# A change to a kernel

A Trainium2 kernel in raw Bass. Each change is traced through the code before it is run; then its result is given, and at the end why.

## The inputs

From the reference program:

~~~python
kernel_name = 'mk_macaron_d1_jaxref_r4_230e6f'
~~~

The reference program's inputs, by name, type and shape:

~~~text
L0_attn_X: float32 [1, 4096, 256]
L0_attn_Wq: float32 [256, 256]
L0_attn_Wk: float32 [256, 256]
L0_attn_Wv: float32 [256, 256]
L0_attn_Wo: float32 [256, 256]
L0_attn_We: float32 [32, 256]
L0_ffn_w_gate: float32 [704, 256]
L0_ffn_w_up: float32 [704, 256]
L0_ffn_w_down: float32 [256, 704]
~~~

## The kernel

This version passes the check below. Parts that the changes do not touch are left out, as marked.

~~~python
from contextlib import ExitStack, contextmanager
import numpy as np
import concourse.bass as bass
from concourse import mybir
F32 = mybir.dt.float32
F32R = mybir.dt.float32r
I32 = mybir.dt.int32
ALU = mybir.AluOpType
ACT = mybir.ActivationFunctionType
AX = mybir.AxisListType
P = 128
T = 4096
TT = T // P
D = 256
KD = D // P
H = 16
# ... lines 17 to 23 left out
QB = 512
NQB = T // QB
# ... lines 26 to 28 left out
HEADS = 2
STEPS = H // HEADS * NQB
# ... lines 31 to 56 left out
def has_next(b):
    return not isinstance(b, int) or b + 1 < NQB
# ... lines 59 to 71 left out
def weights_phase(nc, sem, weights, ident, x_all, x_in, stats, out_w):
    wg, wu, wd, wq, wk, wv, wo, we = weights
    with ExitStack() as ctx:
# ... lines 75 to 78 left out
        raw = [sb(f"raw{m}", [P, width]) for m, width in enumerate(WIDTH)]
        xn = [sb(f"w_xn{m}", [P, width]) for m, width in enumerate(WIDTH)]
        step_sb = [sb(f"w_step{m}", [P, width]) for m, width in enumerate(WIDTH)]
        scale_sb = [sb(f"w_scale{m}", [P, nb]) for m, nb in enumerate(NB)]
# ... lines 83 to 88 left out
        inv = [small_ps[:, n * 96:n * 96 + nb] for n, nb in enumerate(NB)]
# ... lines 90 to 95 left out
        X_LOADS = 4
# ... lines 97 to 102 left out
        for m, name in enumerate(["q", "k", "v", "o"]):
            turns = [(raw_attn[m][:, r, k * P:(k + 1) * P], P, k * D + r * P) for k in range(KD) for r in range(KD)]
            units.append((3 + m, turns, KD * D, out_w[name + "_hi"].rearrange("p a b -> p (a b)"), out_w[name + "_lo"].rearrange("p a b -> p (a b)")))
        turns = [(raw_e[:, k * P:(k + 1) * P], DE, k * DE) for k in range(KD)]
        units.append((7, turns, KD * DE, out_w["e_hi"][:, :, 0:DE], out_w["e_lo"][:, :, 0:DE]))
        def gate_up_units(m, tiles, col):
            for k in range(KD):
                turns = [(raw[m][:, t * D + k * P:t * D + (k + 1) * P], P, t * P) for t in range(tiles)]
                cols = slice(col, col + tiles * P)
                units.append((m, turns, tiles * P, out_w["gu_hi"][:, k, cols], out_w["gu_lo"][:, k, cols]))
        def down_units():
            for k in range(0, KI, 4):
                n = min(4, KI - k)
                turns = [(raw[2][:, r * IP + (k + j) * P:r * IP + (k + j + 1) * P], P, j * D + r * P) for j in range(n) for r in range(KD)]
                units.append((2, turns, n * D, out_w["d_hi"][:, k:k + n, :].rearrange("p a b -> p (a b)"), out_w["d_lo"][:, k:k + n, :].rearrange("p a b -> p (a b)")))
# ... lines 118 to 123 left out
        with nc.Block() as block:
            @block.sync
            def _(sp):
# ... lines 127 to 134 left out
                for c in range(X_LOADS):
                    tiles = slice(c * TT // X_LOADS, (c + 1) * TT // X_LOADS)
                    sp.dma_start(x_all[:, tiles, :], xv[:, tiles, :]).then_inc(x_loaded[c], 16)
            @block.gpsimd
            def _(pool):
                pool.memset(ident[:, :], 0.0).then_inc(ident_ready, 1)
                pool.wait_ge(ident_ready, 1)
                pool.affine_select(out=ident[:, :], in_=ident[:, :], compare_op=ALU.not_equal, fill=1.0,
                                   base=0, pattern=[[-1, P]], channel_multiplier=1).then_inc(ident_ready, 1)
# ... lines 144 to 162 left out
            def _(dve):
# ... lines 164 to 209 left out
            def _(pe):
                pe.wait_ge(ident_ready, 2)
                for u, (m, turns, *_) in enumerate(units):
                    if m < 2:
                        pe.wait_ge(w_back, m + 1)
                    elif m == 2:
# ... lines 216 to 224 left out
            def _(act):
                for m, w in enumerate([wq, wk, wv, wo]):
# ... lines 227 to 273 left out
def ffn_phase(nc, sem, tag, x_all, norm, ident, reload, w, out, saves, x_spill):
    stats, mean, var, tmp, rstd, root = norm
    with ExitStack() as ctx:
# ... lines 277 to 324 left out
        with nc.Block() as block:
            @block.sync
            def _(sp):
                if out is not None:
# ... lines 329 to 342 left out
            def _(pool):
# ... lines 344 to 366 left out
            def _(dve):
# ... lines 368 to 391 left out
                def statistics(t):
                    if out is None:
# ... lines 394 to 476 left out
                if out is None:
                    dve.wait_ge(stats_ready, TT)
            @block.scalar
            def _(act):
# ... lines 481 to 543 left out
            def _(pe):
# ... lines 545 to 561 left out
                def turn_h(t, n):
# ... lines 563 to 568 left out
                    elif not is_first(t):
# ... lines 570 to 582 left out
                if reload is not None:
# ... lines 584 to 620 left out
class Queries:
    COARSE = (3, 2)
    def __init__(self, sem, slots, late_slots, scratch):
        self.scratch = scratch
        take = iter([slots[:, n * QB:(n + 1) * QB] for n in range(slots.shape[1] // QB)] + late_slots)
        self.coarse = [[next(take) for _ in range(count)] for count in self.COARSE]
        self.cross = [next(take) for _ in range(2)]
# ... lines 628 to 631 left out
        self.coarse_loaded = [[sem(f"coarse_queries{head}_{n}") for n in range(count)] for head, count in enumerate(self.COARSE)]
        self.cross_loaded = [sem(f"cross_queries{n}") for n in range(2)]
        self.low_loaded = [[sem(f"low_queries{head}_{n}") for n in range(2)] for head in range(HEADS)]
# ... lines 635 to 651 left out
def head_of(s, head):
    return s // NQB * HEADS + head
def tokens(s):
    return slice(s % NQB * QB, (s % NQB + 1) * QB)
# ... lines 656 to 676 left out
def projection_phase(nc, sem, x_all, norm, ident, w, area, v_all, scratch, x_spilled, first, slots):
    stats, mean, var, tmp, rstd, root = norm
    with ExitStack() as ctx:
# ... lines 680 to 698 left out
        for b in range(NQB):
            OUT.append(OUT[-1] + len(PROD) + (len(V_BANKS) if b < NQB - KEPT else 0))
        def store(eng, b, slot, part):
            n, cols = b % 2, slice(b * QB, (b + 1) * QB)
            rows = (s_hi if part == "hi" else s_lo)[n][:, slot, :].bitcast(F32)
            if slot < 4:
                place = int((part == "lo") == (slot >= 2))
                dst = scratch["qk"[slot // 2]][slot % 2 * P:(slot % 2 + 1) * P, place, cols]
            else:
                place = int(part == "lo")
                dst, rows = scratch["c_key" if slot == 4 else "c_query"][place * DE:(place + 1) * DE, cols], rows[0:DE, :]
            eng.dma_start(dst, rows).then_inc(saved[n], 16)
        with nc.Block() as block:
            @block.gpsimd
            def _(pool):
                pool.memset(slots[:, :].bitcast(F32), 0.0).then_inc(slots_filled, 1)
                pool.memset(v_all[:, :, :, DK:DK + 1], 1.0).then_inc(slots_filled, 1)
            @block.sync
            def _(sp):
                def body(b, n):
                    for slot in range(NS):
                        sp.wait_ge(hi_ready, NS * b + slot + 1)
                        sp.wait_ge(lo_ready, NS * b + slot + 1)
                        if b < NQB - 1:
                            store(sp, b, slot, "hi")
                        store(sp, b, slot, "lo")
                def wait_for_block(b):
                    sp.wait_ge(saved[b % 2], 16 * SAVES * (b // 2 + 1))
                for b in range(NQB):
# ... lines 728 to 735 left out
                    elif b in (3, 5):
# ... lines 737 to 741 left out
                for n in range(2):
                    sp.wait_ge(saved[n], 16 * SAVES * NQB // 2)
                sp.wait_ge(x_spilled, 16 * TT)
            @block.vector
            def _(dve):
# ... lines 747 to 760 left out
                def body(b, n):
# ... lines 762 to 765 left out
                    for i, (bank, scale, slot) in enumerate(SPLITS):
# ... lines 767 to 769 left out
                        dve.scalar_tensor_tensor(out=s_lo[n][:, slot, :], in0=out_ps[:, bank, :], scalar=scale, in1=s_hi[n][:, slot, :].bitcast(F32),
# ... lines 771 to 773 left out
                for b in range(NQB):
                    body(b, b % 2)
            @block.scalar
            def _(act):
# ... lines 778 to 784 left out
                def body(b, n):
                    if b >= 2:
                        act.wait_ge(saved[n], 8 * SAVES * (b - n))
                    for i, (bank, scale, slot) in enumerate(SPLITS):
# ... lines 789 to 791 left out
                        if slot == 5:
                            act.wait_ge(lo_ready, NS * b + 5)
                        act.activation(s_hi[n][:, slot, :], out_ps[:, bank, :], ACT.Copy, scale=scale).then_inc(hi_ready, 1)
                        if b == NQB - 1:
                            act.wait_ge(hi_ready, NS * b + i + 1)
                            store(act, b, slot, "hi")
                    if b >= NQB - KEPT:
                        return
                    for v, bank in enumerate(V_BANKS):
                        act.wait_ge(out_ready, OUT[b] + len(PROD) + 1 + v)
                        for i in range(2):
                            last = act.activation(v_all[:, :, b * QT + 2 * v + i, 0:DK],
                                                  out_ps[:, bank, i * D:(i + 1) * D].rearrange("p (h i) -> p h i", h=H), ACT.Copy)
                        last.then_inc(v_copied, 1)
                x_hi(0, 0)
                for b in range(NQB):
                    body(b, b % 2)
            @block.tensor
            def _(pe):
                def turn(b):
                    pe.wait_ge(xh_ready, b + 1)
                    if not is_first(b):
                        pe.wait_ge(xlo_ready, b)
                    for k in range(KD):
                        for j in range(QT):
                            last = pe.transpose(xt_ps[:, k, j * P:(j + 1) * P], xh[:, j, k * P:(k + 1) * P], ident[:, :])
                    last.then_inc(xt_ready, 1)
                def body(b, n):
                    pe.wait_ge(xlo_ready, b + 1)
                    for name, col, bank in PROD:
                        if bank == NEXT_AFTER and has_next(b):
                            turn(b + 1)
                        if not is_first(b):
                            pe.wait_ge(lo_ready, NS * (b - 1) + SPLIT_BY[bank])
                            if bank == V_BANKS[1] and b <= NQB - KEPT:
                                pe.wait_ge(v_copied, 2 * b)
                        cols = slice(col, col + P)
                        for k in range(KD):
                            last = three_products(pe, out_ps[:, bank, :], w[name + "_hi"][:, k, cols], w[name + "_lo"][:, k, cols],
                                                  xt_hi[n][:, k, :], xt_lo[n][:, k, :], k == 0, k == KD - 1)
                        last.then_inc(out_ready, 1)
                    if b >= NQB - KEPT:
                        return
                    for v, bank in enumerate(V_BANKS):
                        if v == 1:
                            pe.wait_ge(lo_ready, NS * b + SPLIT_BY[bank])
                        for i in range(2):
                            tok = slice((2 * v + i) * P, (2 * v + i + 1) * P)
                            for k in range(KD):
                                last = three_products(pe, out_ps[:, bank, i * D:(i + 1) * D], xt_hi[n][:, k, tok], xt_lo[n][:, k, tok],
                                                      w["v_hi"][:, k, :], w["v_lo"][:, k, :], k == 0, k == KD - 1)
                        last.then_inc(out_ready, 1)
                keep_running(pe, out_ps[:, V_BANKS[0], :], area[:, 0:P], area[:, 0:512], 15)
                turn(0)
                keep_running(pe, out_ps[:, V_BANKS[0], :], area[:, 0:P], area[:, 0:512], 8)
                for b in range(NQB):
                    body(b, b % KEPT)
                keep_running(pe, out_ps[:, V_BANKS[0], :], area[:, 0:P], area[:, 0:512], 32)
COARSE = 3
RING = 8
PAIRS = KT // 2
# ... lines 853 to 863 stand in the diff
            for r in range(2):
                if pattern[r][k] == "C":
                    wave.append((r, None, "coarse", products[r], count))
# ... lines 867 to 877 stand in the diff
GROUP_SEGMENTS, TILES_ENDED = group_of_waves()
# ... lines 879 to 884 stand in the diff
LOW_ROWS = M_ROW + 1 + DK
KEY_PIECES = 5
class Sums:
    ROWS = DK + 1
    BOTH = 32 + DK + 1
    def __init__(self, nc, ctx, sem, inverses, at):
        sb = lambda name, shape: ctx.enter_context(nc.sbuf_tensor(name, shape, F32))
        self.at = at
        self.ot, self.half = sb("ot", [2 * 32 + self.BOTH, QB]), sb("half", [self.BOTH, QB])
        self.total = sb("total", [self.BOTH, QB])
        self.few, self.wide = sb("few", [HEADS * DK, QB // DK]), sb("wide", [32 + DK, QB])
        self.inverses = inverses
        self.ot_ready, self.moved, self.total_ready = sem("ot_ready"), sem("ot_moved"), sem("total_ready")
        self.few_loaded, self.inv_ready, self.inv_saved = sem("few_loaded"), sem("inv_ready"), sem("inv_saved")
        self.spread, self.result_ready, self.stored, self.late_stored = sem("spread"), sem("result_ready"), sem("stored"), sem("late_stored")
    def copy_sum(self, sp, s):
        sp.wait_ge(self.total_ready, s + 1)
        for head in range(HEADS):
            row = 32 * head + DK
            sp.dma_start(self.few[channels(head), :], self.total[row:row + 1, :]).then_inc(self.few_loaded, 16)
    def save_inverse(self, sp, s):
        sp.wait_ge(self.inv_ready, s + 1)
        sp.dma_start(self.inverses[bass.ds(s, 1), :].rearrange("s (p c) -> (s p) c", p=HEADS * DK), self.few[:, :]).then_inc(self.inv_saved, 16)
    def spread_inverse(self, sp, s):
        sp.wait_ge(self.inv_saved, 16 * (s + 1))
        for head in range(HEADS):
            sp.dma_start(self.wide[32 * head:32 * head + DK, :],
                         self.inverses[bass.ds(s, 1), head * QB:(head + 1) * QB].to_broadcast([DK, QB])).then_inc(self.spread, 16)
    def store(self, sp, s, stored):
        for head in range(HEADS):
            first = head_of(s, head) * DK % P
            sp.dma_start(self.at[first:first + DK, head_of(s, head) * DK // P, tokens(s)], self.wide[32 * head:32 * head + DK, :]).then_inc(stored, 16)
    def add_halves(self, eng, s):
        eng.wait_ge(self.ot_ready, s + 2)
        eng.tensor_copy(self.half[:, :], self.ot[2 * 32:2 * 32 + self.BOTH, :]).then_inc(self.moved, 1)
        eng.wait_ge(self.moved, s + 1)
        eng.tensor_tensor(self.total[:, :], self.ot[0:self.BOTH, :], self.half[:, :], ALU.add).then_inc(self.total_ready, 1)
    def invert(self, eng, s):
        eng.wait_ge(self.few_loaded, 16 * HEADS * (s + 1))
        eng.reciprocal(self.few[:, :], self.few[:, :]).then_inc(self.inv_ready, 1)
    def multiply(self, eng, s):
        eng.wait_ge(self.spread, 16 * HEADS * (s + 1))
        eng.tensor_tensor(self.wide[:, :], self.total[0:32 + DK, :], self.wide[:, :], ALU.mult).then_inc(self.result_ready, 1)
def attention_phase(nc, sem, ident, v_all, scratch, sums, first_keys, probs, reload, first, area, second_low, parts, w):
    with ExitStack() as ctx:
        sb = lambda name, shape, dt=F32: ctx.enter_context(nc.sbuf_tensor(name, shape, dt))
        key_a = [first_keys[0], sb("key_a1", [P, T // 2], F32R)]
        key_low = [[first_keys[1], sb("key_b1", [P, T // 2], F32R)], [second_low, sb("key_d1", [P, T // 2], F32R)]]
        key_c = area[:, 2 * QB:2 * QB + T // 2]
        queries = first.queries
        tops = [sb(f"tops{n}", [P, HEADS * QT, KB]) for n in range(2)]
        neg_max = [sb(f"neg_max{n}", [P, HEADS * QT], F32R) for n in range(2)]
        fine = [ctx.enter_context(nc.psum_tensor(f"fine{n}", [P, 2, QB], F32)) for n in range(2)]
        coarse = [ctx.enter_context(nc.psum_tensor(f"coarse{n}", [P, 512], F32)) for n in range(COARSE)]
        o_ps = ctx.enter_context(nc.psum_tensor("o_ps", [P, QB], F32))
        first_banks = [fine[0][:, 0, :]] + [bank[:, :] for bank in coarse]
        idle_banks = [fine[0][:, 1, :], fine[1][:, 0, :], fine[1][:, 1, :], o_ps[:, :]]
        v_banks = [fine[1][:, n, :] for n in range(2)]
# ... lines 943 to 951 left out
        m_loaded = [[sem(f"m_loaded{head}_{n}") for n in range(2)] for head in range(HEADS)]
        late_v, late_copied, part_ready = sem("late_v"), sem("late_copied"), sem("part_ready")
        table_loaded, negated = sem("table_loaded"), sem("negated")
        fine_ready, probs_ready, pv_done = sem("fine_ready"), sem("probs_ready"), sem("pv_done")
        coarse_ready, tops_ready, neg_ready = sem("coarse_ready"), sem("tops_ready"), sem("neg_ready")
        TILES = 2 * HEADS * PAIRS
        P_LEAD, V_LEAD = 2 * TILES_IN_GROUP, 4
        C_DMAS, K_DMAS, LOW_KEYS_DMAS, M_DMAS = [16 * 4, 16 * 2], 16 * 2, 16 * 8, 16 * 2 * QT
        LATE = KEPT * QT // 2
        LATE_BLOCKS = sorted(range(NQB - KEPT, NQB), key=lambda b: b % KEPT < IN_AT)
# ... lines 962 to 964 left out
        def steps(body):
            for s in range(STEPS):
                body(s, s % 2, s // NQB % 2)
        def coarse_bank(t, idx):
            return coarse[(UNITS * t + idx + 1) % COARSE][:, :]
        def of_unit(idx):
            head, rest = divmod(idx, QT * KB)
            return head, rest // KB
        def ring(g, slot):
            return (SLOTS * g + slot) % RING
        with nc.Block() as block:
            @block.gpsimd
            def _(pool):
# ... lines 978 to 980 left out
                        if n == 0 and head == 0:
                            pool.wait_ge(late_v, QT // 2)
                        for r in range(2):
                            link(pool.memset(key_low[head][n][half_rows(r, M_ROW, 1), :].bitcast(F32), 1.0))
                link(pool.memset(sums.wide[:, :], 0.0))
                def negate(s):
                    n = s % 2
                    pool.wait_ge(queries.low_loaded[0][n], queries.LOW_DMAS * (s // 2 + 1))
                    pool.wait_ge(m_loaded[0][n], M_DMAS * (s // 2 + 1))
                    both = slice(0, HALF + LOW_ROWS)
                    pool.tensor_scalar(queries.negated[n][both, :], queries.low[0][n][both, :].bitcast(F32), -1.0, 1.0, ALU.mult, ALU.mult).then_inc(negated, 1)
                pool.wait_ge(late_copied, LATE)
                negate(0)
                for s in range(STEPS):
                    if s > 0:
                        sums.add_halves(pool, s - 1)
                    if s + 1 < STEPS:
                        negate(s + 1)
                    if s > 0:
                        sums.multiply(pool, s - 1)
                pool.wait_ge(part_ready, KD)
                pool.tensor_tensor(parts[1], sums.at[:, :, tokens(0)], parts[0].bitcast(F32), ALU.subtract).then_inc(part_ready, 1)
            @block.sync
            def _(sp):
                def load_low_keys(n, pair, head, high):
                    for r in range(2):
                        rows = channels(pair * HEADS + head)
                        if high:
                            sp.dma_start(in_blocks(key_low[head][n][half_rows(r, M_ROW + 1, DK), :]), every_other(scratch["k"][rows, 0, :], r)).then_inc(low_keys_loaded[n], 16)
                        else:
                            sp.dma_start(in_blocks(key_low[head][n][half_rows(r, 0, M_ROW), :]),
                                         every_other(scratch["k"][rows].rearrange("d two t -> (d two) t"), r)).then_inc(low_keys_loaded[n], 16)
                def load_keys(n, pair):
                    rows = slice(pair * HEADS * DK, (pair + 1) * HEADS * DK)
                    for r in range(2):
                        sp.dma_start(in_blocks(key_a[n][half_rows(r, DE, HEADS * DK), :]), every_other(scratch["k"][rows, 0, :], r)).then_inc(k_loaded[n], 16)
                def load_max(s, head):
                    n = s % 2
                    sp.wait_ge(neg_ready, HEADS * s + head + 1)
                    with nc.allow_non_contiguous_dma(reason="the maxima lie one to a partition"):
                        for r in range(2):
                            for j in range(QT):
                                sp.dma_start(queries.low[head][n][half_rows(r, M_ROW, 1), j * P:(j + 1) * P].bitcast(F32),
                                             neg_max[n][:, head * QT + j:head * QT + j + 1].bitcast(F32)).then_inc(m_loaded[head][n], 16)
                for j in range(PIECES - 2, PIECES):
                    for r in range(2):
                        first.load_keys(sp, j, r)
                for head in range(HEADS):
                    queries.load_low(sp, 0, head)
                for high in range(2):
                    load_low_keys(0, 0, 1, high)
                sp.wait_ge(late_v, QT // 2)
                for high in range(2):
                    load_low_keys(0, 0, 0, high)
# ... lines 1035 to 1041 stand in the diff
                        if s > 0:
                            queries.load_cross(sp, s + 1)
                    if s + 2 < STEPS:
                        for head in range(HEADS):
                            queries.load_coarse(sp, s + 2, head)
                    if s + 1 < STEPS:
                        load_max(s + 1, 0)
                    if s > 0:
                        sums.copy_sum(sp, s - 1)
                        sums.save_inverse(sp, s - 1)
                        if s > 1:
                            sp.wait_ge(sums.stored, 16 * HEADS * (s - 1))
                        sums.spread_inverse(sp, s - 1)
                        sp.wait_ge(sums.result_ready, s)
                        sums.store(sp, s - 1, sums.stored)
                    pair, piece = divmod(s, NQB)
                    if pair + 1 < H // HEADS and piece < KEY_PIECES:
                        if piece < KEY_PIECES - 1:
                            load_low_keys((pair + 1) % 2, pair + 1, piece // 2, piece % 2)
                        else:
                            load_keys((pair + 1) % 2, pair + 1)
                    if s in (2, 3):
                        load_positions(sp, key_a[1], 0, 0, DE, s - 2, c_loaded[1])
                    if s + 1 < STEPS:
                        load_max(s + 1, 1)
                for s in range(STEPS):
                    step(s)
                    part = s - (STEPS - NQB + 1)
                    if 0 <= part < len(reload):
                        for dst, src, loaded in reload[part]:
                            sp.dma_start(dst, src).then_inc(loaded, 16)
            @block.tensor
            def _(pe):
                def first_scores(i):
                    for n in (i, i + 1):
                        if n >= len(first_banks):
                            pe.wait_ge(tops_ready, n - len(first_banks) + 1)
                    for n in (i, i + 1):
                        t, head, q, r, kb = prologue[n]
                        coarse_product(first_banks[n % len(first_banks)], t, head, q, r, kb).then_inc(coarse_ready, 1)
                def first_v(n):
                    b, two = LATE_BLOCKS[n // (QT // 2)], n % (QT // 2)
                    if n >= len(v_banks):
                        pe.wait_ge(late_copied, n - len(v_banks) + 1)
                    for i in range(2):
                        tok = slice((2 * two + i) * P, (2 * two + i + 1) * P)
                        for k in range(KD):
                            last = three_products(pe, v_banks[n % 2][:, i * D:(i + 1) * D], first.xt_hi[b % KEPT][:, k, tok], first.xt_lo[b % KEPT][:, k, tok],
                                                  w["v_hi"][:, k, :], w["v_lo"][:, k, :], k == 0, k == KD - 1)
                    last.then_inc(late_v, 1)
                def coarse_product(bank, t, head, q, r, kb):
                    rows = half_rows(r, 0, A_ROWS + head * DK)
                    return pe.matmul(bank, queries.coarse[head][t % queries.COARSE[head]][rows, q * P:(q + 1) * P],
                                     key_a[t // NQB % 2][rows, kb * 512:(kb + 1) * 512], start=True, stop=True)
                def wait_for_coarse_queries(t, head):
                    count = queries.COARSE[head]
                    pe.wait_ge(queries.coarse_loaded[head][t % count], queries.COARSE_DMAS * (t // count + 1))
                def wait_for_unit(t, idx):
                    if idx % (QT * KB) == 0:
                        wait_for_coarse_queries(t, idx // (QT * KB))
                    if idx == 0 and t % NQB == 0:
                        pair = t // NQB
                        if pair == 1:
                            pe.wait_ge(c_loaded[1], C_DMAS[1])
                        pe.wait_ge(k_loaded[pair % 2], K_DMAS * ((pair + 1) // 2))
                    pe.wait_ge(tops_ready, UNITS * t + idx - COARSE + 1)
                def score_chunk(s, half, kp, slot, pair, r, what, at):
                    cols = slice(pair * P, (pair + 1) * P)
                    if what == "low":
                        rows = half_rows(r, 0, M_ROW + 1)
                        keys, query = key_low[0][kp][rows, cols], queries.low[0][half][rows, :]
                    elif what == "keys":
                        rows = half_rows(r, 0, A_ROWS)
                        keys, query = key_a[kp][rows, cols], queries.coarse[0][s % queries.COARSE[0]][rows, :]
                    elif what == "cross":
                        rows = half_rows(r, 0, HALF)
                        keys, query = key_c[rows, cols], queries.cross[half][rows, :]
                    else:
# ... lines 1120 to 1127 stand in the diff
                        for head in range(HEADS):
                            kt, part = 2 * (2 * g + which) + r, HEADS * r + head
                            last = pe.matmul(o_ps[32 * part:32 * part + DK + 1, :], v_all[:, head_of(s, head), kt, :], probs[:, ring(g, HEADS * head + which), r, :],
                                             start=g == 0 and which == 0, stop=g == NG - 1 and which == 1)
                    last.then_inc(pv_done, 1)
                pe.sem_inc(pv_done, V_LEAD)
                for j in range(PIECES - 2):
                    pe.wait_ge(first.keys_loaded[j], first.KEY_DMAS)
                for t, head in ((0, 0), (0, 1), (1, 0)):
                    wait_for_coarse_queries(t, head)
                done = 0
                for i in range(0, UNITS + AHEAD, 2):
                    if i in FIRST_USE:
                        pe.wait_ge(first.keys_loaded[prologue[i][4]], first.KEY_DMAS)
                    first_scores(i)
                    if i // 2 in V_AFTER:
                        first_v(done)
                        done += 1
                    elif i // 2 > V_AFTER[-1]:
                        if i // 2 == V_AFTER[-1] + 1:
                            pe.wait_ge(late_copied, LATE)
                        for _ in range(PER_PAIR):
                            for quarter, bank in enumerate(idle_banks):
                                rows = slice(quarter * 32, (quarter + 1) * 32)
                                pe.matmul(bank, key_a[0][rows, 0:P], key_a[0][rows, 0:512], start=True, stop=True)
                pe.wait_ge(late_copied, LATE)
                pe.wait_ge(c_loaded[0], C_DMAS[0])
                pe.wait_ge(filled, 9)
                pe.wait_ge(tops_ready, FINE_FREE)
                def body(s, half, kp):
                    count = s // 2 + 1
                    pe.wait_ge(queries.cross_loaded[half], queries.CROSS_DMAS * count)
                    if s % NQB == 0:
                        pe.wait_ge(low_keys_loaded[kp], LOW_KEYS_DMAS * (s // NQB // 2 + 1))
                    for g in range(NG):
                        unit = AHEAD + UNITS_IN_GROUP * g
                        t = s + 1 if unit < UNITS else s + 2
                        for which, waves in enumerate(GROUP_SEGMENTS):
                            for wave in waves:
                                for r, slot, what, at, order in wave:
                                    if slot is None:
                                        if t < STEPS:
                                            idx = unit % UNITS + order
                                            wait_for_unit(t, idx)
# ... lines 1172 to 1180 stand in the diff
                                            pe.wait_ge(m_loaded[0][half], M_DMAS * count)
                                        elif what == "old":
                                            pe.wait_ge(negated, s + 1)
                                        elif what == "new":
                                            pe.wait_ge(queries.low_loaded[1][half], queries.LOW_DMAS * count)
                                            pe.wait_ge(m_loaded[1][half], M_DMAS * count)
                                    last = score_chunk(s, half, kp, slot, 2 * g + slot % 2, r, what, at)
                                    if at == len(PARTS[slot // HEADS]) - 1:
                                        last.then_inc(fine_ready, 1)
                            if g > 0:
                                times_v(s, g - 1, which)
# ... lines 1192 to 1202 stand in the diff
                        act.wait_ge(sums.total_ready, s)
                    act.activation(sums.ot[:, :], o_ps[0:2 * 32 + sums.BOTH, :], ACT.Copy).then_inc(sums.ot_ready, 1)
                def high_part(k):
                    act.wait_ge(sums.stored, 16 * HEADS * (STEPS - NQB + 1))
                    act.activation(parts[0][:, k, :], sums.at[:, k, tokens(0)], ACT.Copy).then_inc(part_ready, 1)
                def late_copy(n):
                    act.wait_ge(late_v, n + 1)
                    for i in range(2):
                        last = act.activation(v_all[:, :, LATE_BLOCKS[n // (QT // 2)] * QT + 2 * (n % (QT // 2)) + i, 0:DK],
                                              v_banks[n % 2][:, i * D:(i + 1) * D].rearrange("p (h i) -> p h i", h=H), ACT.Copy)
                    last.then_inc(late_copied, 1)
                for j in range(PIECES - 2, PIECES):
                    for r in range(2):
                        first.load_key_positions(act, j, r)
                for n in range(LATE):
                    late_copy(n)
                    if n < 2:
                        for r in range(2):
                            load_positions(act, key_c, n * DE, (1 - n) * DE, DE, r, c_loaded[0])
                    elif n == 2:
                        for s in range(2):
                            queries.load_cross(act, s)
                act.activation(sums.few[0:1, 0:1], ident[0:1, 0:1], ACT.Exp).then_inc(table_loaded, 1)
                act.wait_ge(table_loaded, 1)
                act.sem_inc(probs_ready, P_LEAD)
# ... lines 1228 to 1245 stand in the diff
                def reduce(t, idx):
                    if t < STEPS:
                        head, q = of_unit(idx)
                        dve.wait_ge(coarse_ready, UNITS * t + idx + 1)
                        dve.tensor_reduce(tops[t % 2][:, head * QT + q, idx % KB:idx % KB + 1], coarse_bank(t, idx), AX.X, ALU.max).then_inc(tops_ready, 1)
                def first_max(i):
                    t, head, q, r, kb = prologue[i]
                    dve.wait_ge(coarse_ready, i + 1)
                    dve.tensor_reduce(tops[t][:, head * QT + q, 2 * kb + r:2 * kb + r + 1], first_banks[i % len(first_banks)], AX.X, ALU.max).then_inc(tops_ready, 1)
                def max_rows(t, head, done):
                    if t < STEPS:
                        n, mine = t % 2, slice(head * QT, (head + 1) * QT)
                        dve.wait_ge(tops_ready, UNITS * t + done)
                        if t >= 2:
                            dve.wait_ge(m_loaded[head][n], M_DMAS * (t // 2))
                        dve.tensor_reduce(neg_max[n][:, mine], tops[n][:, mine, :], AX.X, ALU.max, negate=True).then_inc(neg_ready, 1)
                for i in range(UNITS + AHEAD):
                    first_max(i)
                    for head in range(HEADS):
                        if i == HEAD_DONE[head]:
                            max_rows(0, head, HEAD_DONE[head])
                def body(s, half, kp):
                    for idx in range(AHEAD, UNITS):
                        reduce(s + 1, idx)
                        if idx == QT * KB:
                            max_rows(s + 1, 0, QT * KB)
                        if idx == INVERT_AFTER and s > 0:
                            sums.invert(dve, s - 1)
                    for idx in range(AHEAD):
                        reduce(s + 2, idx)
                        if idx == 0:
                            max_rows(s + 1, 1, UNITS)
                steps(body)
def output_phase(nc, sem, x_all, norm, w, parts, reload, x_reload, sums, more):
    stats, at = norm[0], sums.at
    with ExitStack() as ctx:
        sb = lambda name, shape, dt=F32: ctx.enter_context(nc.sbuf_tensor(name, shape, dt))
        AT, Y = 4, 3
        at_hi, at_lo = [[sb(f"o_{part}{n}", [P, KD, QB], F32R) for n in range(AT)] for part in ("at_hi", "at_lo")]
        y_ps = [ctx.enter_context(nc.psum_tensor(f"o_y_ps{n}", [P, QT, D], F32)) for n in range(Y)]
        ahi_ready, alo_ready, y_ready, x_done, stats_done = sem("o_ahi_ready"), sem("o_alo_ready"), sem("o_y_ready"), sem("o_x_done"), sem("o_stats_done")
        LAST = STEPS - 1
        def low(eng, b):
            eng.wait_ge(ahi_ready, b)
            if b > AT:
                eng.wait_ge(y_ready, b - AT + 1)
            eng.tensor_tensor(at_lo[b % AT][:, :, :], at[:, :, tokens(b)], at_hi[b % AT][:, :, :].bitcast(F32), ALU.subtract).then_inc(alo_ready, 1)
        with nc.Block() as block:
            @block.sync
            def _(sp):
                sums.copy_sum(sp, LAST)
                sums.save_inverse(sp, LAST)
                sp.wait_ge(sums.stored, 16 * HEADS * LAST)
                sums.spread_inverse(sp, LAST)
# ... lines 1300 to 1304 left out
            def _(act):
                act.wait_ge(sums.stored, 16 * HEADS * LAST)
                for b in range(1, NQB):
                    if b == NQB - 1:
# ... lines 1309 to 1311 left out
                    act.activation(at_hi[b % AT][:, :, :], at[:, :, tokens(b)], ACT.Copy).then_inc(ahi_ready, 1)
            @block.gpsimd
            def _(pool):
                pool.wait_ge(alo_ready, 1)
                pool.wait_ge(sums.total_ready, LAST + 1)
                for b in range(2, NQB):
                    low(pool, b)
            @block.tensor
            def _(pe):
                pe.wait_ge(*reload)
                for b in range(NQB):
# ... lines 1323 to 1334 left out
            def _(dve):
# ... lines 1336 to 1342 left out
                for b in range(NQB):
# ... lines 1344 to 1352 left out
                statistics(NQB - 1)
                dve.wait_ge(stats_done, TT)
def macaron_kernel(nc, x, wq, wk, wv, wo, we, w_gate, w_up, w_down, out):
    with ExitStack() as ctx:
        sem = lambda name: ctx.enter_context(nc.semaphore(name))
        def sbufs(stack, shapes):
            return {name: stack.enter_context(nc.sbuf_tensor(name, shape, dt)) for name, (shape, dt) in shapes.items()}
        FFN_W = {"gu_hi": ([P, KD, 2 * I], F32R), "gu_lo": ([P, KD, 2 * I], F32R), "d_hi": ([P, KI, D], F32R), "d_lo": ([P, KI, D], F32R)}
        OUT_W = {"o_hi": ([P, KD, D], F32R), "o_lo": ([P, KD, D], F32R)}
        ATTN_W = {f"{n}_{part}": ([P, KD, P if n == "e" else D], F32R) for n in "vqke" for part in ("hi", "lo")}
        dram = {name: nc.dram_tensor("saved_" + name, shape, F32, kind="Internal").ap() for name, (shape, dt) in {**FFN_W, **OUT_W}.items()}
        scratch = {name: nc.dram_tensor("scratch_" + name, [rows, T], F32, kind="Internal").ap()
                   for name, rows in [("c_key", 2 * DE), ("c_query", 2 * DE)]} | {n: nc.dram_tensor("scratch_" + n, [D, 2, T], F32, kind="Internal").ap() for n in "qk"} | {"inv_sums": nc.dram_tensor("scratch_inv_sums", [STEPS, HEADS * QB], F32, kind="Internal").ap()}
# ... lines 1366 to 1388 left out
        early_sb = sbufs(ctx, {"key_a0": ([P, T // 2], F32R), "slots": ([P, 10 * QB], F32R), "turned_x": ([P, IN_AT * 2 * KD * QB], F32R), "key_b0": ([P, T // 2], F32R)})
        queries = Queries(sem, early_sb["slots"], [area[:, cols] for cols in SLOTS_IN_AREA], scratch)
        first = First(sem, early_sb["key_a0"], queries, (early_sb["turned_x"], early_sb["key_b0"]), scratch)
        projection_phase(nc, sem, x_all, norm, ident, w, area, v_all, scratch, x_spilled, first, early_sb["slots"])
        at = early_sb["turned_x"][:, :].bitcast(F32).rearrange("p (k t) -> p k t", k=KD)
        both = ctx.enter_context(ExitStack())
        sums = Sums(nc, both, sem, scratch["inv_sums"], at)
        first_keys = [early_sb["key_a0"], early_sb["key_b0"]]
        again, early = {}, []
        for keys, part in zip(first_keys, ("hi", "lo")):
            cols = 0
            for n, (shape, dt), loaded in (("d_" + part, FFN_W["d_" + part], ffn_reload), ("o_" + part, OUT_W["o_" + part], o_reload)):
                again[n] = keys[:, cols:cols + shape[1] * shape[2]].rearrange("p (a b) -> p a b", a=shape[1])
                early.append((again[n].bitcast(F32), dram[n], loaded))
                cols += shape[1] * shape[2]
        probs = x_all[:, :, :].rearrange("p t d -> p (t d)").rearrange("p (i r q) -> p i r q", r=2, q=QB)
# ... lines 1405 to 1410 left out
        attention_phase(nc, sem, ident, v_all, scratch, sums, first_keys, probs, reload, first, area, second_low, parts, w)
        again.update({n: home[:, 0:KD * 2 * I].rearrange("p (a b) -> p a b", a=KD) for n, home in (("gu_hi", early_sb["slots"]), ("gu_lo", area))})
# ... lines 1413 to 1416 left out
def kernel(**inputs):
# ... lines 1418 to 1421 left out
    for name in INS:
        a = np.ascontiguousarray(inputs[name])
        arrays[f"in_{name}"] = a
        args.append(nc.dram_tensor(f"in_{name}", a.shape, mybir.dt.from_np(a.dtype), kind="ExternalInput").ap())
    args.append(nc.dram_tensor("out_x", (1, T, D), F32, kind="ExternalOutput").ap())
    macaron_kernel(nc, *args)
    return run_bass_kernel_spmd(nc, [arrays], core_ids=[0]).results[0]["out_x"]
~~~

## The check

Each version is built for the chip and then run in the instruction-level simulator with its race detector on. The run must end, and the outputs must be finite and agree with the reference within bounds. A version can fail by a data race, a semaphore race, a deadlock, NaN or inf, wrong values, a read of memory that it has not written, or a refusal by the build. The simulator fills memory that was never written with NaN and refuses most reads of bytes that still belong to an earlier tile.

## Change 1, to the kernel above

~~~diff
--- before.py
+++ after.py
@@ -853,11 +853,13 @@
 NG = PAIRS // 2
 UNITS = HEADS * QT * KB
 AHEAD = 16
-SEGMENTS = [("CffffffC", "fCfffffC"), ("CfCfff", "CffffC")]
+SEGMENTS = [("CfffffC", "ffffCfC"), ("CfffffC", "fCfCfff")]
+TILES_OF_SEGMENT = [(0, 3), (2, 1)]
 PARTS = [["keys", "cross", "low"], ["old", "new"]]
 def group_of_waves():
     segments, ended, products, count = [], [], [0, 0], 0
-    for head, pattern in enumerate(SEGMENTS):
+    for tiles, pattern in zip(TILES_OF_SEGMENT, SEGMENTS):
+        todo = [(slot, at) for slot in tiles for at in range(len(PARTS[slot // HEADS]))]
         waves, chunks = [], [0, 0]
         for k in range(max(len(half) for half in pattern)):
             wave = []
@@ -867,11 +869,11 @@
                     products[r] += 1
                     count += 1
                 else:
-                    which, at = divmod(chunks[r], len(PARTS[head]))
-                    wave.append((r, HEADS * head + which, PARTS[head][at], at, None))
+                    slot, at = todo[chunks[r]]
+                    wave.append((r, slot, PARTS[slot // HEADS][at], at, None))
                     chunks[r] += 1
             wave.sort(key=lambda item: item[1] is None or item[3] == 0)
-            ended += [(slot, r) for r, slot, what, at, order in wave if slot is not None and at == len(PARTS[head]) - 1]
+            ended += [(slot, r) for r, slot, what, at, order in wave if slot is not None and at == len(PARTS[slot // HEADS]) - 1]
             waves.append(wave)
         segments.append(waves)
     return segments, ended
@@ -879,6 +881,13 @@
 UNITS_IN_GROUP = sum(half.count("C") for pattern in SEGMENTS for half in pattern)
 SLOTS = 2 * HEADS
 TILES_IN_GROUP = 2 * SLOTS
+GROUP_BEFORE = 3
+def tiles_until(group, slot, r):
+    e = TILES_ENDED.index((slot, r))
+    missing = 2 if group > 0 else sum(s == GROUP_BEFORE for s, _ in TILES_ENDED[:e + 1])
+    return TILES_IN_GROUP * group + e + 1 - missing
+def tiles_of_slots(group, slots):
+    return max(tiles_until(group, slot, r) for slot, r in TILES_ENDED if slot in slots)
 INVERT_AFTER = 50
 A_ROWS = DE + DK
 M_ROW = 2 * DK
@@ -1035,7 +1044,8 @@
                 for head in range(HEADS):
                     load_max(0, head)
                 def step(s):
-                    sp.wait_ge(probs_ready, P_LEAD + TILES * s)
+                    if s > 0:
+                        sp.wait_ge(probs_ready, P_LEAD + tiles_of_slots(NG * s, [GROUP_BEFORE]))
                     if s + 1 < STEPS:
                         for head in range(HEADS):
                             queries.load_low(sp, s + 1, head)
@@ -1120,8 +1130,16 @@
                         rows = half_rows(r, 0, LOW_ROWS)
                         keys, query = (key_low[0][kp][rows, cols], queries.negated[half][rows, :]) if what == "old" else (key_low[1][kp][rows, cols], queries.low[1][half][rows, :])
                     return pe.matmul(fine[slot % 2][:, r, :], keys, query, start=what == "keys", stop=what in ("low", "new"), skip_group_check=what in PARTS[1])
+                def second_of_before(group, r, what, at):
+                    if at == 0:
+                        pe.wait_ge(probs_ready, P_LEAD + tiles_until(group - 1, 1, r))
+                    s, g = divmod(group - 1, NG)
+                    last = score_chunk(s, s % 2, s // NQB % 2, GROUP_BEFORE, 2 * g + 1, r, what, at)
+                    if at == len(PARTS[1]) - 1:
+                        last.then_inc(fine_ready, 1)
                 def times_v(s, g, which):
-                    pe.wait_ge(probs_ready, P_LEAD + TILES * s + TILES_IN_GROUP * (g + 1))
+                    group = NG * s + g
+                    pe.wait_ge(probs_ready, P_LEAD + (tiles_of_slots(group, [0, 2]) if which == 0 else tiles_of_slots(group + 1, [GROUP_BEFORE])))
                     if g == 0 and which == 0:
                         pe.wait_ge(sums.ot_ready, s + 1)
                     for r in range(2):
@@ -1172,9 +1190,17 @@
                                             head, q = of_unit(idx)
                                             coarse_product(coarse_bank(t, idx), t, head, q, r, at).then_inc(coarse_ready, 1)
                                         continue
-                                    if at == 0:
-                                        earlier = TILES_ENDED.index(((slot - 2) % SLOTS, r)) + 1 - (TILES_IN_GROUP if slot < 2 else 0)
-                                        pe.wait_ge(probs_ready, P_LEAD + TILES * s + TILES_IN_GROUP * g + earlier)
+                                    group = NG * s + g
+                                    if slot == GROUP_BEFORE:
+                                        if group > 0:
+                                            second_of_before(group, r, what, at)
+                                        continue
+                                    if at == 0 and slot == 0 and group > 0:
+                                        pe.wait_ge(probs_ready, P_LEAD + tiles_until(group - 1, 2, r))
+                                    elif at == 0 and slot == 2:
+                                        pe.wait_ge(probs_ready, P_LEAD + tiles_until(group, 0, r))
+                                    elif at == 0 and slot == 1 and group > 0:
+                                        pe.wait_ge(probs_ready, P_LEAD + tiles_until(group, GROUP_BEFORE, r))
                                     if g == 0 and slot % 2 == 0:
                                         if what == "low":
                                             pe.wait_ge(queries.low_loaded[0][half], queries.LOW_DMAS * count)
@@ -1192,11 +1218,17 @@
                             elif s > 0:
                                 times_v(s - 1, NG - 1, which)
                 steps(body)
+                for at, what in enumerate(PARTS[1]):
+                    for r in range(2):
+                        second_of_before(NG * STEPS, r, what, at)
                 for which in range(2):
                     times_v(STEPS - 1, NG - 1, which)
                 keep_running(pe, coarse[0][:, :], key_a[1][half_rows(0, 0, A_ROWS), 0:P], key_a[1][half_rows(0, 0, A_ROWS), 0:512], 10)
             @block.scalar
             def _(act):
+                def exp_of_tile(group, slot, r):
+                    act.wait_ge(fine_ready, tiles_until(group, slot, r))
+                    act.activation(probs[:, ring(group - (slot == GROUP_BEFORE), slot), r, :], fine[slot % 2][:, r, :], ACT.Exp).then_inc(probs_ready, 1)
                 def take_sums(s):
                     act.wait_ge(pv_done, V_LEAD + 2 * NG * (s + 1))
                     if s > 0:
@@ -1228,18 +1260,24 @@
                 act.sem_inc(sums.ot_ready, 1)
                 def body(s, half, kp):
                     for g in range(NG):
-                        started = set()
+                        started, group = set(), NG * s + g
                         for e, (slot, r) in enumerate(TILES_ENDED):
+                            if slot == GROUP_BEFORE:
+                                if group > 0:
+                                    exp_of_tile(group, slot, r)
+                                continue
                             if slot < 2 and slot not in started:
-                                act.wait_ge(pv_done, 2 * (NG * s + g) + slot + 1)
+                                act.wait_ge(pv_done, 2 * group + slot + 1)
                                 started.add(slot)
-                            act.wait_ge(fine_ready, TILES * s + TILES_IN_GROUP * g + e + 1)
-                            act.activation(probs[:, ring(g, slot), r, :], fine[slot % 2][:, r, :], ACT.Exp).then_inc(probs_ready, 1)
+                            exp_of_tile(group, slot, r)
                             if g == 0 and e == TILES_IN_GROUP - 1 and s > 0:
                                 take_sums(s - 1)
                             if s == STEPS - 1 and g == 1 and e % SLOTS == SLOTS - 1:
                                 high_part(e // SLOTS)
                 steps(body)
+                for slot, r in TILES_ENDED:
+                    if slot == GROUP_BEFORE:
+                        exp_of_tile(NG * STEPS, slot, r)
                 take_sums(STEPS - 1)
             @block.vector
             def _(dve):
~~~

### Trace

1. Hunks in diff order.
   - SEGMENTS is rewritten, TILES_OF_SEGMENT is added, and `group_of_waves` takes its tiles from it. This alters matmul order and TILES_ENDED.
   - GROUP_BEFORE, `tiles_until` and `tiles_of_slots` are new. They give thresholds for `fine_ready` and `probs_ready`.
   - SP `step` waits on `probs_ready` only for s > 0.
   - PE gains `second_of_before` (slot 3 of the previous group, banks fine1) and new thresholds in `times_v`.
   - The PE body takes new `probs_ready` waits per slot.
   - The PE tail adds slot 3 for group NG * STEPS.
   - Act gets `exp_of_tile`, a changed body and a tail for slot 3.

2. Pattern counts. Segment 0 has five f in each half, which matches slot 0 (3 parts) plus slot 3 (2 parts). Segment 1 has five in each half, matching slot 2 (2) plus slot 1 (3). There are 4 + 4 C, so UNITS_IN_GROUP is still 8, and `products` reaches 4 for each r as before.

3. TILES_ENDED by hand, with the sort.
   - Segment 0: k=2 ends (0,1). k=3 ends (0,0). k=5 ends (3,0) and (3,1).
   - Segment 1: k=2 ends (2,0) and (2,1). k=5 ends (1,0). k=6 ends (1,1).
   - The list is (0,1), (0,0), (3,0), (3,1), (2,0), (2,1), (1,0), (1,1), with indices 0 to 7.

4. `tiles_until` on first trips. Group 0 emits no slot 3, so the true order is (0,1)=1, (0,0)=2, (2,0)=3, (2,1)=4, (1,0)=5, (1,1)=6. The function gives e + 1 minus the slot 3 entries seen: 1, 2, 5-2=3, 4, 5, 6. Group 1 gives (0,1) = 8+1-2 = 7, the seventh tile. Slot 3 of group 1 gives 9 and 10, also right. A middle group, 100, starts at 801-2 = 799, and the true previous total is 6 + 99*8 = 798. The counts agree.

5. Is the accumulation in fine kept in order? "old"/"new" use `start=False` on top of the head 0 scores. Slot 2 follows slot 0 in fine0. Slot 3 of group-1 now runs in segment 0 of the next group, before slot 1's "keys" restarts fine1 in segment 1. Slot 1 waits for `tiles_until(group, GROUP_BEFORE, r)`, the exp that reads slot 3. Slot 3's "old" waits for `tiles_until(group - 1, 1, r)`, the exp of slot 1. Slot 0 waits for the exp of (2, r) of group-1, and slot 2 waits for slot 0's. Each bank fine[x][:, r, :] therefore alternates under a wait.

6. Can `probs` be overwritten early? Slot 3 goes to `ring(group - 1, 3)`. Its last reader is `times_v` of group-3 with which = 1. The act wait for slot 1 of group-1, `pv_done` >= 2(group-1)+2, with V_LEAD 4 means 2·group-4 real increments, which is group-3 including which = 1. Act executed that wait earlier, so the slot is free.

7. Do the deferred reads of `queries.low[1]`, `negated` and `key_low` meet a reload? At s = 1, SP waits for P_LEAD + tiles_of_slots(8, [3]) = 16 + 64 + 4 - 2 = 82. That is after the exp of the last slot 3 of step 0, so `load_low(s+1)` into the old half is ordered. `negate(s+1)` waits on `low_loaded`, which follows that load. At s = 0 the load goes to half 1, which no step has read. The `load_low_keys` at s = 8 also comes behind this wait.

8. Coarse queries. `load_coarse(s+2)` for head 1 reuses the buffer of step s. Its products finished in step s-1 (units of t = s end by g = 5), before SP's wait is met. For s = 0, those products belong to the prologue. SP reaches `load_coarse(2, 1)` after `load_max(0, ...)`, which needs neg_ready for both heads and hence all 64 reductions of t = 0. That order is covered.

9. Middle liveness. In group G, act takes slot 0, slot 3 of G-1, slot 2, slot 1. PE issues the same order, with `times_v(g-1, 0)` after segment 0 and `times_v(g-1, 1)` after segment 1. The latter needs slot 3 of G-1, already issued in segment 0. `take_sums(s-1)` runs after all eight exps of group 8s, and PE's `times_v` there does not depend on it. No cycle forms.

10. Last trip. KT = 32 is implied by T/2 = 16 tiles per half, so PAIRS = 16, NG = 8, STEPS = 64 and NG * STEPS = 512. After `steps(body)` PE has raised `fine_ready` by 6 + 511*8 = 4094. The tail calls `second_of_before(512, r, ...)`. Its waits are `tiles_until(511, 1, r)`, that is 4093 and 4094 above P_LEAD, and both are reachable. It then raises `fine_ready` twice, to 4096.

11. What does act wait for in its tail? `exp_of_tile(512, 3, 0)` waits `fine_ready >= tiles_until(512, 3, 0)`. There e = 2 and group > 0 gives missing = 2, so the threshold is 8*512 + 3 - 2 = 4097. For (3,1) it is 4098. The formula counts (0,1) and (0,0) of group 512, which are never computed. Only 4096 increments exist.

12. Could something else lift `fine_ready`? The printed leads are `pe.sem_inc(pv_done, V_LEAD)`, `act.sem_inc(probs_ready, P_LEAD)` and `act.sem_inc(sums.ot_ready, 1)`. None touches `fine_ready`. The group 0 threshold of 1 on the first tile also fits a start at zero. An unseen lead of 2 would break the pairing of waits from the first tile.

13. The same miscount sits on PE. `times_v(63, 7, 1)` waits for P_LEAD + tiles_of_slots(512, [3]) = P_LEAD + 4098, while `probs_ready` can reach at most P_LEAD + 4096. Act stands at 4097, so `probs_ready` stops at P_LEAD + 4094. PE passes which = 0 (8*511+6-2 = 4092) and stops at which = 1. `take_sums(63)` never runs, and `copy_sum` for LAST never gets its data.

14. Weighing. The banks, ring slots, reloads and middle counts are ordered by the waits followed above. New operands keep the same engines, memories and shapes. The tail threshold is a plain count that falls short by one on every schedule: act waits for 4097 with 4096 ever posted, and PE waits behind it. The forecast is a hang at the end of attention.

Verdict before the run: it deadlocks (chance of passing: 3 in 100).

### Result

The version deadlocked.

~~~text
DeadlockException: Deadlock detected!
simulate(): machine quiescent with 43 timeline(s) still parked — deadlock:
  core 0 I-35819: parked on SemWait { wait: SyncWait { sync_type: semaphore, id: 217, ant_name: Some("probs_ready"), wait_mode: sem_ge_imm, wait_value: Some(4114), wait_reg: None }, receive_overhead_ns: 29 }
  core 0 I-3693: parked on SemWait { wait: SyncWait { sync_type: semaphore, id: 213, ant_name: Some("part_ready"), wait_mode: sem_ge_imm, wait_value: Some(2), wait_reg: None }, receive_overhead_ns: 35 }
  core 0 I-45284: parked on SemWait { wait: SyncWait { sync_type: semaphore, id: 216, ant_name: Some("fine_ready"), wait
~~~

## Trying a fix

Steps 11 and 13 found one fault. The `probs_ready` wait for 4114 is PE's last `times_v`: P_LEAD 16 plus 4098, while tiles end at 4096. Group NG * STEPS computes only slot 3, yet `tiles_until` counts (0,1) and (0,0) in it. The cut `fine_ready` line hides its value. The `part_ready` wait for 2 is Pool's wait for KD, a second fault no step found. TILES_ENDED[3] is (3,1), and the new `continue` skips the check `e % SLOTS == SLOTS - 1` there. So `high_part(0)` never runs, only `high_part(1)` at e = 7, and `part_ready` stays at 1. A repair must drop the two uncomputed tiles inside `tiles_until`, which serves both engines, and let slot 3 reach the checks after its exp.

~~~diff
--- before.py
+++ after.py
@@ -886,4 +886,6 @@
     e = TILES_ENDED.index((slot, r))
     missing = 2 if group > 0 else sum(s == GROUP_BEFORE for s, _ in TILES_ENDED[:e + 1])
+    if group == NG * STEPS:
+        missing += sum(s != GROUP_BEFORE for s, _ in TILES_ENDED[:e + 1])
     return TILES_IN_GROUP * group + e + 1 - missing
 def tiles_of_slots(group, slots):
@@ -1263,12 +1265,9 @@
                         started, group = set(), NG * s + g
                         for e, (slot, r) in enumerate(TILES_ENDED):
-                            if slot == GROUP_BEFORE:
-                                if group > 0:
-                                    exp_of_tile(group, slot, r)
-                                continue
                             if slot < 2 and slot not in started:
                                 act.wait_ge(pv_done, 2 * group + slot + 1)
                                 started.add(slot)
-                            exp_of_tile(group, slot, r)
+                            if slot != GROUP_BEFORE or group > 0:
+                                exp_of_tile(group, slot, r)
                             if g == 0 and e == TILES_IN_GROUP - 1 and s > 0:
                                 take_sums(s - 1)
~~~

The tail thresholds become 4095 and 4096, exactly the last two increments, so PE's final wait is P_LEAD + 4096 and `take_sums(63)` can run. `high_part(0)` returns at e = 3, its `sums.stored` wait met by step 57, so `part_ready` reaches 2. Other groups keep their counts. The remaining risk is a fault in the output phase or an overlap of `parts` with late reads, whose home is in left-out lines; that weighs little. Chance of passing: 88 in 100.

The patched version passed the check.

The run confirms both hunks together: the build, the race detector and the values pass, with no run on a chip. Neither hunk was run alone, so neither is proven by itself. The patch cures both faults: thresholds drop only for group `NG * STEPS`, the deferral of slot 3 stays, and no wait is given up; `high_part(0)` brings back its own wait on `sums.stored`. The home of `parts` lies in left-out lines, which the forecast's risk rested on. The tail counts could also be corrected where the tail forms them; `tiles_until` is one place that serves both engines.

## Why change 1 failed

The rule for the tail comes from the code: a wait for at least a count must not exceed the increments ever posted. Before the change, Act computed all eight tiles of TILES_ENDED in each group, so `TILES * s + TILES_IN_GROUP * g + e + 1` named no tile of an unrun group.

The second fault has its own rule: a loop turn that skips or moves its work must still reach the checks keyed to the loop index, or what those checks still have to do must be done elsewhere. `high_part(e // SLOTS)` has to fire at e = 3 and e = 7, once for each of the KD parts. The earlier loop had no `continue`, so both turns reached it.

The Trainium skill's page "Debugging Trainium Hangs" lists unsatisfiable semaphore waits as a cause of hangs, so a chip would be expected to hang too (not run).

The trace in hindsight. The forecast of a deadlock was right. Steps 10, 11 and 13 decided it. The trace missed the second fault: step 9 followed Act's tile order and `take_sums`, but not `high_part`. Mending the tail alone would, by the code, still leave Pool waiting. The patched version passed with both places mended. Steps 10 and 12 rested partly on left-out lines, for KT and for any lead on `fine_ready`. The printed wait value confirms the group count of 512, and the pass with the new tail thresholds fits the absence of a lead.

To carry over. When a tile's work is deferred into the next group, recount the drain group's thresholds against the increments really posted. When a `continue` is added to a loop, check every later line of the body that is keyed to the loop index, such as `e % SLOTS == SLOTS - 1`.
